# A change to a kernel

A Trainium2 kernel in Tile for eight cores. Each change is traced through the code before it is run; then its result is given, and at the end why.

## The inputs

From the reference program:

~~~python
kernel_name = 'mk_adaln_d1_jaxref_r8_ed7e6e'
~~~

The reference program's inputs, by name, type and shape, before any split over the cores:

~~~text
L0_attn_x: bfloat16 [16, 512, 128]
L0_attn_norm_g: bfloat16 [128]
L0_attn_norm_b: bfloat16 [128]
L0_attn_f_Win: bfloat16 [512, 128]
L0_attn_f_convw: bfloat16 [256, 1, 4]
L0_attn_f_convb: bfloat16 [256]
L0_attn_f_Wx: bfloat16 [40, 256]
L0_attn_f_Wdt: bfloat16 [256, 8]
L0_attn_f_bdt: bfloat16 [256]
L0_attn_f_Alog: bfloat16 [256, 16]
L0_attn_f_D: bfloat16 [256]
L0_attn_f_Wout: bfloat16 [128, 256]
L0_attn_b_Win: bfloat16 [512, 128]
L0_attn_b_convw: bfloat16 [256, 1, 4]
L0_attn_b_convb: bfloat16 [256]
L0_attn_b_Wx: bfloat16 [40, 256]
L0_attn_b_Wdt: bfloat16 [256, 8]
L0_attn_b_bdt: bfloat16 [256]
L0_attn_b_Alog: bfloat16 [256, 16]
L0_attn_b_D: bfloat16 [256]
L0_attn_b_Wout: bfloat16 [128, 256]
L0_ffn_gate_w: bfloat16 [128, 8]
L0_ffn_ew1: bfloat16 [8, 128, 256]
L0_ffn_ew2: bfloat16 [8, 128, 256]
L0_ffn_ew3: bfloat16 [8, 256, 128]
L0_ffn_sw1: bfloat16 [128, 256]
L0_ffn_sw2: bfloat16 [128, 256]
L0_ffn_sw3: bfloat16 [256, 128]
L0_c: bfloat16 [16, 128]
L0_wmod: bfloat16 [128, 768]
~~~

## The kernel

This version passes the check below.

~~~python
import concourse.bass as bass
import concourse.tile as tile
from concourse import mybir
F32 = mybir.dt.float32
BF = mybir.dt.bfloat16
ALU = mybir.AluOpType
ACT = mybir.ActivationFunctionType
ET = mybir.EngineType
PSUM = bass.MemoryType.PSUM
SH = ("core_a", "core_b", "hbm")
DIRS = ("f", "b")
LA = 18
NH = 3
ND = 6
def input_shard_spec():
    return {"L0_attn_x": (SH, None, None), "L0_c": (SH, None)}
def kernel(tc, ins, outs):
    with (
        tc.tile_pool(name="cst", bufs=1) as cst,
        tc.tile_pool(name="wk", bufs=2) as wk,
        tc.tile_pool(name="pb", bufs=3, space=PSUM) as pbp,
        tc.tile_pool(name="py", bufs=2, space=PSUM) as pyp,
        tc.tile_pool(name="pa", bufs=1, space=PSUM) as pap,
        tc.tile_pool(name="pm", bufs=2, space=PSUM) as pmp,
        tc.tile_pool(name="dr", bufs=1, space=bass.MemoryType.DRAM) as drp,
        tc.manual_schedule(engines={ET.Activation, ET.DVE, ET.Pool, ET.PE}),
    ):
        body(tc, ins, outs, cst, wk, pbp, pyp, pap, pmp, drp)
def body(tc, ins, outs, cst, wk, pbp, pyp, pap, pmp, drp):
    nc = tc.nc
    out = outs[0]
    nd = ins["L0_attn_x"]
    V, S, P, PE = nc.vector, nc.scalar, nc.gpsimd, nc.tensor
    def pm(dtype=F32, n=512):
        return pmp.tile([128, n], dtype, name="pm", tag="pm")
    def pb_(dtype=F32, n=512):
        return pbp.tile([128, n], dtype, name="pb", tag="pb")
    xs = [cst.tile([128, 4, 128], BF, name=f"xs{b}") for b in range(2)]
    def load_x(eng, b):
        eng.dma_start(xs[b][:].rearrange("p (c j) d -> p c j d", c=2), nd[b].rearrange("(c p j) d -> p c j d", c=2, p=128))
    cT = cst.tile([128, 2], BF, name="cT")
    nc.sync.dma_start(cT[:], ins["L0_c"][:, :].rearrange("b k -> k b"))
    load_x(nc.sync, 0)
    wmod = cst.tile([128, 768], BF, name="wmod")
    S.dma_start(wmod[:], ins["L0_wmod"][:, :])
    W = {}
    def load_win(eng, z):
        p = f"L0_attn_{z}_"
        w = W[z] = {}
        w["Win"] = cst.tile([128, 4, 128], BF, name=f"Win{z}")
        eng.dma_start(w["Win"][:], ins[p + "Win"][:, :].rearrange("(c e) d -> e c d", e=128))
        sm = w["sm"] = cst.tile([128, 2, 23], BF, name=f"sm{z}")
        eng.dma_start(sm[:, :, 0:4], ins[p + "convw"][:, :, :].rearrange("(h p) o j -> p h (o j)", p=128))
    def load_w(eng, z, skip):
        if not skip:
            load_win(eng, z)
        p = f"L0_attn_{z}_"
        w = W[z]
        sm = w["sm"]
        eng.dma_start(sm[:, :, 4:5], ins[p + "convb"][:].rearrange("(h p o) -> p h o", p=128, o=1))
        w["Wx"] = cst.tile([40, 256], BF, name=f"Wx{z}")
        eng.dma_start(w["Wx"][:], ins[p + "Wx"][:, :])
        w["Wdt"] = cst.tile([128, 2, 8], BF, name=f"Wdt{z}")
        eng.dma_start(w["Wdt"][:], ins[p + "Wdt"][:, :].rearrange("(h p) r -> p h r", p=128))
        eng.dma_start(sm[:, :, 5:6], ins[p + "bdt"][:].rearrange("(h p o) -> p h o", p=128, o=1))
        eng.dma_start(sm[:, :, 6:7], ins[p + "D"][:].rearrange("(h p o) -> p h o", p=128, o=1))
        eng.dma_start(sm[:, :, 7:23], ins[p + "Alog"][:, :].rearrange("(h p) n -> p h n", p=128))
    ngb = cst.tile([128, 2], BF, name="ngb")
    load_w(nc.sync, "f", 0)
    P.dma_start(ngb[:, 0:1], ins["L0_attn_norm_g"][:].rearrange("(p o) -> p o", o=1))
    P.dma_start(ngb[:, 1:2], ins["L0_attn_norm_b"][:].rearrange("(p o) -> p o", o=1))
    load_x(nc.sync, 1)
    ones = cst.tile([128, 4], BF, name="ones")
    V.memset(ones[:], 1.0)
    one32 = cst.tile([128, 1], F32, name="one32")
    V.memset(one32[:], 1.0)
    idb = cst.tile([128, 128], BF, name="idb")
    idf = cst.tile([128, 128], F32, name="idf")
    def diag(o, i, n):
        P.affine_select(
            out=o, in_=i.unsqueeze(2).to_broadcast([128, n, 128]), pattern=[[0, n], [-1, 128]],
            base=0, channel_multiplier=1, compare_op=ALU.is_equal, fill=0.0)
    diag(idb[:].unsqueeze(1), ones[:, 0:1], 1)
    mhalf = cst.tile([128, 8], F32, name="mhalf")
    V.memset(mhalf[:], -0.5)
    ngf = cst.tile([128, 2], F32, name="ngf")
    xnT = [cst.tile([128, 518], BF, name=f"xnT{b}") for b in range(2)]
    for b in range(2):
        P.memset(xnT[b][:, 0:3], 0.0)
        P.memset(xnT[b][:, 515:518], 0.0)
    one_r = cst.tile([1, 128], BF, name="one_r")
    V.memset(one_r[:], 1.0)
    inc_r = cst.tile([1, 384], BF, name="inc_r")
    V.memset(inc_r[:], 0.0)
    V.memset(inc_r[:, 128:256], 1.0)
    sc = cst.tile([128, 2], F32, name="sc")
    S.activation(sc[:], mhalf[:, 0:2], ACT.Silu)
    S.activation(sc[:], cT[:], ACT.Silu)
    load_win(S, "b")
    load_w(nc.sync, "b", 1)
    s2 = cst.tile([128, 2, 2], BF, name="s2")
    scb = [cst.tile([128, 2, 128], BF, name=f"scb{b}") for b in range(2)]
    mod = cst.tile([128, 2, 768], F32, name="mod")
    def mod_s():
        V.tensor_copy(s2[:, 0], sc[:])
        V.tensor_tensor(out=s2[:, 1], in0=sc[:], in1=s2[:, 0], op=ALU.subtract)
        for b in range(2):
            V.tensor_copy(scb[b][:], s2[:, :, b].unsqueeze(2).to_broadcast([128, 2, 128]))
    def mod_mm(b, q, pool=pm):
        ps = pool()
        PE.matmul(ps[:, 0:384], lhsT=one_r[:], rhs=inc_r[:], start=True, stop=False)
        for i in range(2):
            PE.matmul(ps[:, 0:384], lhsT=scb[b][:, i, :], rhs=wmod[:, q * 384:(q + 1) * 384], start=False, stop=(i == 1))
        S.activation(mod[:, b, q * 384:(q + 1) * 384], ps[:, 0:384], ACT.Copy)
    def M(b, i):
        return mod[:, b, i * 128:(i + 1) * 128]
    def bc4(b, i):
        return M(b, i).unsqueeze(1).to_broadcast([128, 4, 128])
    def gates():
        g = mod[:].rearrange("p b (i d) -> p b i d", i=6)[:, :, 2::3, :]
        sg = wk.tile([128, 2, 2, 128], F32, name="sg", bufs=1)
        ng = wk.tile([128, 2, 2, 128], F32, name="ng", bufs=1)
        V.tensor_scalar(out=sg[:], in0=g, scalar1=0.0, scalar2=2.0, op0=ALU.is_ge, op1=ALU.mult)
        V.tensor_scalar(out=ng[:], in0=g, scalar1=-1.0, scalar2=0.25, op0=ALU.mult, op1=ALU.max)
        V.tensor_tensor(out=ng[:], in0=ng[:], in1=g, op=ALU.max)
        V.scalar_tensor_tensor(out=g, in0=sg[:], scalar=-1.0, in1=ng[:], op0=ALU.add, op1=ALU.mult)
    def stats(src, nj=4):
        st = wk.tile([128, 4, 6], F32, name="st")
        mv = wk.tile([128, 4, 2], F32, name="mv")
        rs = wk.tile([128, 4], F32, name="rs")
        for j in range(nj):
            V.bn_stats(out=st[:, j, :], in_=src[:, j, :])
        for j in range(nj):
            V.bn_aggr(out=mv[:, j, :], in_=st[:, j, :])
        V.tensor_scalar_add(rs[:, 0:nj], mv[:, 0:nj, 1], 1e-5)
        P.tensor_tensor(out=rs[:, 0:nj], in0=rs[:, 0:nj], in1=mhalf[:, 0:nj], op=ALU.pow)
        return mv, rs
    def apply(dst, src, b, isc, ish, mv, rs, nj=4):
        for j in range(nj):
            V.scalar_tensor_tensor(out=dst[:, j, :], in0=src[:, j, :], scalar=mv[:, j, 0:1], in1=M(b, isc), op0=ALU.subtract, op1=ALU.mult)
        for j in range(nj):
            V.scalar_tensor_tensor(out=dst[:, j, :], in0=dst[:, j, :], scalar=rs[:, j:j + 1], in1=M(b, ish), op0=ALU.mult, op1=ALU.add)
    xg = [cst.tile([128, 4, 128], F32, name=f"xg{b}") for b in range(2)]
    hs = {}
    sts = {}
    def norm1s(b):
        sts[b] = stats(xs[b])
    def norm1a(b):
        h = hs[b] = wk.tile([128, 4, 128], F32, name="h")
        apply(h, xs[b], b, 1, 0, *sts[b])
        sts[b] = stats(h)
    def norm2a(b):
        h = hs[b]
        xh = wk.tile([128, 4, 128], BF, name="xh", bufs=1)
        mv, rs = sts[b]
        for j in range(4):
            V.tensor_scalar(out=xh[:, j, :], in0=h[:, j, :], scalar1=mv[:, j, 0:1], scalar2=rs[:, j:j + 1], op0=ALU.subtract, op1=ALU.mult)
        sts[b, 0] = xh
    def norm2t(b):
        ps = sts[b, 1] = pm(BF)
        for j in range(4):
            PE.transpose(ps[:, j * 128:(j + 1) * 128], sts[b, 0][:, j, :], idb[:])
    def norm2b(b):
        S.activation(
            xnT[b][:, 3:515].rearrange("d (c p j) -> d c j p", c=2, j=2),
            sts[b, 1][:].rearrange("d (c j p) -> d c j p", c=2, j=2), ACT.Identity, scale=ngf[:, 0:1], bias=ngf[:, 1:2])
    def norm_x(b):
        P.tensor_tensor(out=xg[b][:], in0=hs[b][:], in1=bc4(b, 2), op=ALU.mult)
        P.tensor_tensor(out=xg[b][:], in0=xg[b][:], in1=xs[b][:], op=ALU.add)
    def prep_s(z):
        smf = W[z]["smf"] = cst.tile([128, 2, 23], F32, name=f"smf{z}")
        V.tensor_copy(smf[:, :, 0:5], W[z]["sm"][:, :, 0:5])
    def prep_s2(z):
        V.tensor_copy(W[z]["smf"][:, :, 5:23], W[z]["sm"][:, :, 5:23])
    def prep_d(z):
        w = W[z]
        for hf in range(2):
            dw = w["dw", hf] = wk.tile([128, 4, 128], BF, name="dw")
            diag(dw[:], w["smf"][:, hf, 0:4], 4)
    def prep_w(z):
        w = W[z]
        WT = w["WT"] = cst.tile([128, 2, 4, 128], BF, name=f"WT{z}")
        for hf in range(2):
            ps = pb_()
            for j in range(4):
                PE.matmul(ps[:, j * 128:(j + 1) * 128], lhsT=w["Win"][:, hf, :], rhs=w["dw", hf][:, j, :], start=True, stop=True)
            S.activation(WT[:, hf], ps[:].rearrange("p (j e) -> p j e", j=4), ACT.Copy)
    def prep_x(z):
        w = W[z]
        ps = pm(BF)
        for hf in range(2):
            PE.transpose(ps[:, hf * 40:(hf + 1) * 40], w["Wx"][:, hf * 128:(hf + 1) * 128], idb[0:40, 0:40])
        for hf in range(2):
            PE.transpose(ps[0:8, 128 + hf * 128:256 + hf * 128], w["Wdt"][:, hf, :], idb[:])
        WxT = w["WxT"] = cst.tile([128, 2, 40], BF, name=f"WxT{z}")
        WdT = w["WdT"] = cst.tile([8, 256], BF, name=f"WdT{z}")
        S.activation(WxT[:].rearrange("p h r -> p (h r)"), ps[:, 0:80], ACT.Copy)
        S.activation(WdT[:], ps[0:8, 128:384], ACT.Copy)
        ps = pm(BF)
        for hf in range(2):
            PE.transpose(ps[:, hf * 128:(hf + 1) * 128], w["Win"][:, 2 + hf, :], idb[:])
        WzT = w["WzT"] = cst.tile([128, 256], BF, name=f"WzT{z}")
        S.activation(WzT[:], ps[:, 0:256], ACT.Copy)
    def prep_D(z):
        dD = W[z]["dD"] = cst.tile([128, 2, 128], BF, name=f"dD{z}")
        diag(dD[:], W[z]["smf"][:, :, 6], 2)
    def prep_wout(z):
        w = W[z]
        Wout = cst.tile([128, 256], BF, name=f"Wout{z}")
        nc.sync.dma_start(Wout[:], ins[f"L0_attn_{z}_Wout"][:, :])
        ps = pm(BF)
        for hf in range(2):
            PE.transpose(ps[:, hf * 128:(hf + 1) * 128], Wout[:, hf * 128:(hf + 1) * 128], idb[:])
        WoT = cst.tile([128, 256], BF, name=f"WoT{z}")
        S.activation(WoT[:], ps[:, 0:256], ACT.Copy)
        w["WoG"] = [cst.tile([128, 2, 128], BF, name=f"WoG{z}{b}") for b in range(2)]
        for b in range(2):
            P.tensor_tensor(out=w["WoG"][b][:], in0=WoT[:].rearrange("p (h d) -> p h d", h=2),
                            in1=M(b, 2).unsqueeze(1).to_broadcast([128, 2, 128]), op=ALU.mult)
    u = [[cst.tile([128, 2, 512], BF, name=f"u{b}{zi}") for zi in range(2)] for b in range(2)]
    zs = [[cst.tile([128, 2, 512], BF, name=f"zs{b}{zi}") for zi in range(2)] for b in range(2)]
    def in_u(b, zi, hf, pool=pm):
        w = W[DIRS[zi]]
        ps = pool()
        for j in range(4):
            s = j if zi == 0 else 6 - j
            PE.matmul(ps[:], lhsT=w["WT"][:, hf, j, :], rhs=xnT[b][:, s:s + 512], start=(j == 0), stop=(j == 3))
        S.activation(u[b][zi][:, hf], ps[:], ACT.Silu, bias=w["smf"][:, hf, 4:5])
    def in_z(b, zi, hf, pool=pm):
        w = W[DIRS[zi]]
        ps = pool()
        PE.matmul(ps[:], lhsT=w["WzT"][:, hf * 128:(hf + 1) * 128], rhs=xnT[b][:, 3:515], start=True, stop=True)
        S.activation(zs[b][zi][:, hf], ps[:], ACT.Silu)
    dts = {}
    Bg = {}
    Cg = {}
    Cbt = {}
    xds = {}
    A = [cst.tile([128, 2, 16], F32, name=f"A{zi}") for zi in range(2)]
    cdr = drp.tile([2, 2, 16, 512], BF, name="cdr")
    def xproj(b, zi):
        w = W[DIRS[zi]]
        uu = u[b][zi]
        ps = pm()
        for hf in range(2):
            PE.matmul(ps[0:40, :], lhsT=w["WxT"][:, hf, :], rhs=uu[:, hf, :], start=(hf == 0), stop=(hf == 1))
        xds[b, zi, 1] = ps
        ps = xds[b, zi, 2] = pm()
        for tt in range(4):
            for hf in range(2):
                PE.matmul(ps[:, tt * 32:(tt + 1) * 32], lhsT=uu[:, hf, tt * 128:(tt + 1) * 128],
                          rhs=w["WxT"][:, hf, 8:40], start=(hf == 0), stop=(hf == 1))
    def xproj_e(b, zi):
        xd = xds[b, zi] = wk.tile([40, 512], BF, name="xd")
        V.tensor_copy(xd[:], xds[b, zi, 1][0:40, :])
        nc.sync.dma_start(cdr[zi, b], xd[24:40, :])
        ps = xds[b, zi, 2]
        pv = ps[:, 0:128].rearrange("p (t n) -> p t n", t=4)
        bg = Bg[b, zi] = wk.tile([128, 4, 4, 4], BF, name="Bg")
        V.tensor_copy(bg[:].rearrange("p g t n -> p t g n"), pv[:, :, 0:16].rearrange("p t (g n) -> p t g n", g=4))
        cg = Cg[b, zi] = wk.tile([128, 4, 4], BF, name="Cg")
        if cpath(b, zi, 0):
            V.tensor_copy(cg[:], pv[:, :, 16::4])
    def cpath(b, zi, g):
        return b == 1
    def load_C(b, zi, g):
        Cb = Cbt[b, zi, g] = cst.tile([128, 4, 512], BF, name="Cb", tag="Cb", bufs=4)
        f = 1 if cpath(b, zi, g) else 0
        nc.sync.dma_start(Cb[:, f:4], cdr[zi, b, 4 * g + f:4 * g + 4].unsqueeze(0).to_broadcast([128, 4 - f, 512]))
    def dtproj(b, zi, hf):
        w = W[DIRS[zi]]
        if hf == 0:
            dts[b, zi] = cst.tile([128, 2, 512], F32, name="dt", tag="dt", bufs=3)
        ps = pm()
        PE.matmul(ps[:], lhsT=w["WdT"][:, hf * 128:(hf + 1) * 128], rhs=xds[b, zi][0:8, :], start=True, stop=True)
        S.activation(dts[b, zi][:, hf], ps[:], ACT.Softplus, bias=w["smf"][:, hf, 5:6])
    dgt = {}
    duT = {}
    pys = {}
    a_t = {}
    b_t = {}
    hh_t = {}
    units = []
    for b in range(2):
        units += [(b, 0, 0, 0, 512), (b, 0, 1, 0, 512)]
        units += [(b, 1, hf, lo, lo + 256) for lo in (256, 0) for hf in range(2)]
    NK = 16 * len(units)
    T = []
    for k in range(NK):
        T.append(0.0 if k == 0 else T[-1] + (units[(k - 1) // 16][4] - units[(k - 1) // 16][3]) / 512)
    kp = [[cst.tile([128, 16], F32, name=f"kp{b}{hf}") for hf in range(2)] for b in range(2)]
    zdr = drp.tile([5, 128, 128, 16], BF, name="zdr")
    def zero_diag():
        zt = cst.tile([128, 128, 16], BF, name="dgt", tag="dgt", bufs=ND)
        V.memset(zt[:], 0.0)
        for g in range(5):
            nc.sync.dma_start(zdr[g], zt[:])
    def diag_bc(b, zi, g):
        t = cst.tile([128, 128, 16], BF, name="dgt", tag="dgt", bufs=ND)
        src = (Bg[b, zi][:, g] if g < 4 else Cg[b, zi][:]).rearrange("p t n -> p (t n)")
        if (b, zi) == (0, 0):
            tv = t[:].rearrange("p e r -> p (e r)").rearrange("p (r e) -> p r e", r=16)
            diag(tv, src, 16)
            dgt[b, zi, g] = lambda tt, q, tv=tv: tv[:, tt * 4 + q, :]
        else:
            dgt[b, zi, g] = lambda tt, q, t=t: t[:, :, tt * 4 + q]
            base = zdr[g]
            dd = bass.AP(tensor=base.tensor, offset=base.offset, ap=[[129 * 16, 128], [1, 16]])
            nc.sync.dma_start(dd, src)
            nc.sync.dma_start(t[:], zdr[g])
    def prep_unit(b, zi, hf):
        du = duT[b, zi, hf, 0] = wk.tile([128, 512], BF, name="du", bufs=1)
        (V if (b, zi, hf) == (0, 0, 0) else P).tensor_tensor(out=du[:], in0=dts[b, zi][:, hf], in1=u[b][zi][:, hf], op=ALU.mult)
    def prep_unit_t(b, zi, hf):
        du = duT[b, zi, hf, 0]
        ps = pm(BF)
        for tt in range(4):
            PE.transpose(ps[:, tt * 128:(tt + 1) * 128], du[:, tt * 128:(tt + 1) * 128], idb[:])
        t = duT[b, zi, hf] = wk.tile([128, 512], BF, name="duT")
        S.activation(t[:], ps[:], ACT.Copy)
    def loc(k):
        ui, n = divmod(k, 16)
        b, zi, hf, lo, hi = units[ui]
        return ui, n, b, zi, hf, lo, hi, n // 4, n % 4
    def tile_of(k):
        ui, n = divmod(k, 16)
        half = units[ui][4] - units[ui][3] == 256
        return (ui, n // 2 if half else n), half
    def emit_a(k):
        ui, n, b, zi, hf, lo, hi, g, q = loc(k)
        (_, i), half = tile_of(k)
        if not half or n % 2 == 0:
            t = cst.tile([128, 512], BF, name="a", tag="a", bufs=LA + 2)
            a_t["t"] = t
        v = a_t["t"][:, (n % 2) * 256:(n % 2) * 256 + 256] if half else a_t["t"][:]
        a_t[k] = v
        S.activation(v, dts[b, zi][:, hf, lo:hi], ACT.Exp, scale=A[zi][:, hf, n:n + 1])
    def pb_mm(k):
        ui, n, b, zi, hf, lo, hi, g, q = loc(k)
        pb = b_t[k] = pb_()
        for tt in range(lo // 128, hi // 128):
            PE.matmul(pb[:, tt * 128 - lo:(tt + 1) * 128 - lo], lhsT=duT[b, zi, hf][:, tt * 128:(tt + 1) * 128], rhs=dgt[b, zi, g](tt, q), start=True, stop=True)
    def scan(k):
        ui, n, b, zi, hf, lo, hi, g, q = loc(k)
        w = hi - lo
        if q == 0:
            hh_t[ui, g, 0] = wk.tile([128, 512], BF, name="hq")
            dst = hh_t[ui, g, 0][:, :w]
        else:
            if q == 1:
                hh_t[ui, g] = wk.tile([128, 3, 512], BF, name="hh", bufs=NH)
            dst = hh_t[ui, g][:, q - 1, :w]
        a, pb = a_t[k], b_t[k][:, :w]
        if zi == 0:
            V.tensor_tensor_scan(out=dst, data0=a, data1=pb, initial=0.0, op0=ALU.mult, op1=ALU.add)
        else:
            ini = 0.0 if hi == 512 else kp[b][hf][:, n:n + 1]
            V.tensor_tensor_scan(out=dst[:, ::-1], data0=a[:, ::-1], data1=pb[:, ::-1], initial=ini, op0=ALU.mult, op1=ALU.add)
    def carry(k):
        ui, n, b, zi, hf, lo, hi, g, q = loc(k)
        if zi == 1 and lo == 256:
            if q == 0:
                P.tensor_copy(kp[b][hf][:, n:n + 1], hh_t[ui, g, 0][:, 0:1])
            elif q == 3:
                P.tensor_copy(kp[b][hf][:, n - 2:n + 1], hh_t[ui, g][:, :, 0])
    def c_trans(k):
        ui, n, b, zi, hf, lo, hi, g, q = loc(k)
        w = hi - lo
        if n == 0:
            pys[ui] = pyp.tile([128, 512], F32, name="py")
            PE.matmul(pys[ui][:, :w], lhsT=W[DIRS[zi]]["dD"][:, hf, :], rhs=u[b][zi][:, hf, lo:hi], start=True, stop=False, skip_group_check=True)
        hqT = hh_t[ui, g, 1] = wk.tile([128, 512], BF, name="hqT")
        if not cpath(b, zi, g):
            P.tensor_tensor(out=hqT[:, :w], in0=hh_t[ui, g, 0][:, :w], in1=Cbt[b, zi, g][:, 0, lo:hi], op=ALU.mult)
            return
        ps = pm(BF)
        for tt in range(w // 128):
            PE.transpose(ps[:, tt * 128:(tt + 1) * 128], hh_t[ui, g, 0][:, tt * 128:(tt + 1) * 128], idb[:])
        S.activation(hqT[:, :w], ps[:, :w], ACT.Copy)
    def c_mm(k):
        ui, n, b, zi, hf, lo, hi, g, q = loc(k)
        w = hi - lo
        hqT = hh_t[ui, g, 1]
        if not cpath(b, zi, g):
            PE.matmul(pys[ui][:, :w], lhsT=idb[:], rhs=hqT[:, :w], start=False, stop=False, skip_group_check=True)
            return
        for tt in range(w // 128):
            PE.matmul(pys[ui][:, tt * 128:(tt + 1) * 128], lhsT=hqT[:, tt * 128:(tt + 1) * 128], rhs=dgt[b, zi, 4](lo // 128 + tt, g), start=False, stop=False, skip_group_check=True)
    def h_c(k):
        ui, n, b, zi, hf, lo, hi, g, q = loc(k)
        w = hi - lo
        hc = hh_t[ui, g, 2] = wk.tile([128, 3, 512], BF, name="hc")
        eng = V if k == NK - 1 else P
        eng.tensor_tensor(out=hc[:, :, :w], in0=hh_t[ui, g][:, :, :w], in1=Cbt[b, zi, g][:, 1:4, lo:hi], op=ALU.mult)
    def n_sum(k):
        ui, n, b, zi, hf, lo, hi, g, q = loc(k)
        w = hi - lo
        for i in range(3):
            PE.matmul(pys[ui][:, :w], lhsT=idb[:], rhs=hh_t[ui, g, 2][:, i, :w], start=False, stop=(g == 3 and i == 2), skip_group_check=True)
    def fin_unit(ui):
        b, zi, hf, lo, hi = units[ui]
        V.tensor_tensor(out=zs[b][zi][:, hf, lo:hi], in0=zs[b][zi][:, hf, lo:hi], in1=pys[ui][:, :hi - lo], op=ALU.mult)
    acc_bf = [cst.tile([128, 4, 128], BF, name=f"acc{b}") for b in range(2)]
    gw = cst.tile([128, 8], BF, name="gw")
    w1 = cst.tile([128, 9, 256], BF, name="w1")
    w2 = cst.tile([128, 9, 256], BF, name="w2")
    w3 = cst.tile([128, 9, 2, 128], BF, name="w3")
    EX = (8, 0, 1, 2, 3, 4, 5, 6, 7)
    def load_moe():
        e = nc.sync
        e.dma_start(gw[:], ins["L0_ffn_gate_w"][:, :])
        e.dma_start(w1[:, 8, :], ins["L0_ffn_sw1"][:, :])
        e.dma_start(w2[:, 8, :], ins["L0_ffn_sw2"][:, :])
        e.dma_start(w3[:, 8, :, :], ins["L0_ffn_sw3"][:, :].rearrange("(k h) d -> h k d", h=128))
        e.dma_start(w1[:, 0:8, :], ins["L0_ffn_ew1"][:, :, :].rearrange("e d h -> d e h"))
        e.dma_start(w2[:, 0:8, :], ins["L0_ffn_ew2"][:, :, :].rearrange("e d h -> d e h"))
        for kk in range(2):
            e.dma_start(w3[:, 0:8, kk, :], ins["L0_ffn_ew3"][:, kk * 128:(kk + 1) * 128, :].rearrange("e h d -> h e d"))
    class Post:
        def __init__(self, b, c):
            self.b, self.c = b, c
            self.sl, self.x2 = {}, {}
        def bc(self, i, n=2):
            return M(self.b, i).unsqueeze(1).to_broadcast([128, n, 128])
        def outproj(self):
            b, c = self.b, self.c
            ps = self.ps = pm()
            for j in range(2):
                for zi, z in enumerate(DIRS):
                    for hf in range(2):
                        PE.matmul(ps[:, j * 128:(j + 1) * 128], lhsT=zs[b][zi][:, hf, c * 256 + j:(c + 1) * 256:2], rhs=W[z]["WoG"][b][:, hf, :],
                                  start=(zi == 0 and hf == 0), stop=(zi == 1 and hf == 1))
        def add_x1(self):
            x1 = self.x1 = xg[self.b][:, 2 * self.c:2 * self.c + 2]
            V.tensor_tensor(out=x1, in0=x1, in1=self.ps[:, 0:256].rearrange("p (j d) -> p j d", j=2), op=ALU.add)
            self.st = stats(x1, 2)
        def norm(self):
            h2 = self.h2 = wk.tile([128, 2, 128], F32, name="h2", bufs=1)
            apply(h2, self.x1, self.b, 4, 3, *self.st, nj=2)
            self.h2b = wk.tile([128, 2, 128], BF, name="h2b")
            P.tensor_copy(self.h2b[:], h2[:])
        def trans(self):
            ps = self.ps = pm()
            for j in range(2):
                PE.transpose(ps[:, j * 128:(j + 1) * 128], self.h2[:, j, :], idf[:])
        def evac(self):
            self.hT = wk.tile([128, 256], BF, name="hT")
            S.activation(self.hT[:], self.ps[:, 0:256], ACT.Copy)
        def low(self):
            self.lT = wk.tile([128, 256], BF, name="lT", bufs=1)
            V.tensor_tensor(out=self.lT[:], in0=self.ps[:, 0:256], in1=self.hT[:], op=ALU.subtract)
        def logits(self):
            ps = self.ps2 = pm()
            for j in range(2):
                PE.matmul(ps[:, j * 8:(j + 1) * 8], lhsT=self.hT[:, j * 128:(j + 1) * 128], rhs=gw[:], start=True, stop=False)
                PE.matmul(ps[:, j * 8:(j + 1) * 8], lhsT=self.lT[:, j * 128:(j + 1) * 128], rhs=gw[:], start=False, stop=True)
        def gate_a(self):
            lg = self.lg = wk.tile([128, 2, 8], F32, name="lg", bufs=1)
            V.tensor_copy(lg[:].rearrange("p j e -> p (j e)"), self.ps2[:, 0:16])
            mx = self.mx = wk.tile([128, 2, 8], F32, name="mx", bufs=1)
            for j in range(2):
                V.max(out=mx[:, j, :], in_=lg[:, j, :])
            th = self.th = wk.tile([128, 2], F32, name="th", bufs=1)
            V.tensor_tensor(out=th[:], in0=mx[:, :, 0], in1=mx[:, :, 1], op=ALU.subtract)
            S.activation(th[:], th[:], ACT.Tanh, scale=0.5)
        def gate_b(self):
            lg, mx, th = self.lg, self.mx, self.th
            wg = self.wg = wk.tile([128, 2, 8], F32, name="wg")
            p2 = wk.tile([128, 2], F32, name="p2", bufs=1)
            m1 = wk.tile([128, 2, 8], F32, name="m1", bufs=1)
            m2 = wk.tile([128, 2, 8], F32, name="m2", bufs=1)
            b8 = lambda t: t.unsqueeze(2).to_broadcast([128, 2, 8])
            V.tensor_tensor(out=m1[:], in0=lg[:], in1=b8(mx[:, :, 0]), op=ALU.is_ge)
            V.tensor_tensor(out=m2[:], in0=lg[:], in1=b8(mx[:, :, 1]), op=ALU.is_ge)
            V.tensor_scalar(out=p2[:], in0=th[:], scalar1=-0.5, scalar2=0.5, op0=ALU.mult, op1=ALU.add)
            V.tensor_tensor(out=m1[:], in0=m1[:], in1=b8(th[:]), op=ALU.mult)
            V.tensor_tensor(out=m2[:], in0=m2[:], in1=b8(p2[:]), op=ALU.mult)
            V.tensor_tensor(out=wg[:], in0=m1[:], in1=m2[:], op=ALU.add)
            self.dg = {}
            self.xsT = wk.tile([128, 8, 256], BF, name="xsT", bufs=1)
        def route_d(self, j):
            dg = self.dg[j] = wk.tile([128, 8, 128], BF, name="dgw")
            diag(dg[:], self.wg[:, j, :], 8)
        def route(self, j, e4, pool, eng):
            ps = pool()
            for e in range(4):
                PE.matmul(ps[:, e * 128:(e + 1) * 128], lhsT=self.h2b[:, j, :], rhs=self.dg[j][:, e4 * 4 + e, :], start=True, stop=True)
            o, i = self.xsT[:, e4 * 4:e4 * 4 + 4, j * 128:(j + 1) * 128], ps[:].rearrange("p (e t) -> p e t", e=4)
            if eng is V:
                V.tensor_copy(o, i)
            else:
                S.activation(o, i, ACT.Copy)
        def ex_1(self, e, pool, dst=None):
            ps = pool()
            for hf in range(2):
                PE.matmul(ps[:, hf * 256:(hf + 1) * 256], lhsT=w1[:, e, hf * 128:(hf + 1) * 128], rhs=self.hT[:], start=True, stop=True)
            self.sl[e] = wk.tile([128, 512], BF, name="sl", bufs=3)[:] if dst is None else dst
            S.activation(self.sl[e], ps[:], ACT.Silu)
        def ex_2(self, e, pool, evac):
            ps = pool()
            for hf in range(2):
                PE.matmul(ps[:, hf * 256:(hf + 1) * 256], lhsT=w2[:, e, hf * 128:(hf + 1) * 128],
                          rhs=self.hT[:] if e == 8 else self.xsT[:, e], start=True, stop=True)
            self.x2[e] = ps[:]
            if evac:
                self.x2[e] = wk.tile([128, 512], BF, name="x2")[:]
                S.activation(self.x2[e], ps[:], ACT.Copy)
        def ex_p(self, e):
            V.tensor_tensor(out=self.sl[e], in0=self.sl[e], in1=self.x2[e], op=ALU.mult)
        def ex_3(self, e):
            if e == 8:
                self.acc = pap.tile([128, 512], F32, name="pa")
            for hf in range(2):
                for j in range(2):
                    PE.matmul(self.acc[:, j * 128:(j + 1) * 128], lhsT=self.sl[e][:, hf * 256 + j * 128:hf * 256 + (j + 1) * 128], rhs=w3[:, e, hf, :],
                              start=(e == 8 and j == 0 and hf == 0), stop=(e == 7 and hf == 1), skip_group_check=True)
        def finish(self):
            o1 = wk.tile([128, 2, 128], F32, name="o1", bufs=1)
            V.tensor_tensor(out=o1[:], in0=self.bc(5), in1=self.acc[:, 0:256].rearrange("p (j d) -> p j d", j=2), op=ALU.mult)
            V.tensor_tensor(out=acc_bf[self.b][:, 2 * self.c:2 * self.c + 2], in0=o1[:], in1=self.x1, op=ALU.add)
        def gather(self):
            b, c = self.b, self.c
            every = cst.tile([128, 8, 256], BF, name="dgt", tag="dgt", bufs=ND)
            with tc.collective(replica_groups=[list(range(8))], shared_outs=[every[:]], sems=1) as cc:
                (recv,) = cc.sems
                cc.remote_dma_broadcast_einops(every[:], acc_bf[b][:, 2 * c:2 * c + 2].rearrange("p j d -> p (j d)"), remote_sem=recv, repeat="R p f -> S p R f")
                cc.wait_inc(recv, 16, acquire=[every[:]])
            nc.sync.dma_start(
                out=out[:, :, :].rearrange("(r b) (c p j) d -> b c p r (j d)", b=2, c=2, p=128)[b, c], in_=every[:])
    mod_s()
    norm1s(0)
    mod_mm(0, 0, pb_)
    prep_s("f")
    prep_d("f")
    prep_x("f")
    norm1a(0)
    prep_w("f")
    V.tensor_copy(ngf[:], ngb[:])
    prep_s2("f")
    S.activation(A[0][:], W["f"]["smf"][:, :, 7:23], ACT.Exp)
    S.activation(sc[:], sc[:], ACT.Silu)
    norm2a(0)
    norm2t(0)
    norm2b(0)
    in_u(0, 0, 0, pb_)
    in_u(0, 0, 1, pb_)
    V.tensor_scalar(out=A[0][:], in0=A[0][:], scalar1=-1.0, scalar2=None, op0=ALU.mult)
    prep_s("b")
    prep_s2("b")
    norm1s(1)
    prep_D("f")
    prep_d("b")
    mod_mm(1, 0)
    norm1a(1)
    xproj(0, 0)
    xproj_e(0, 0)
    for g in range(4):
        load_C(0, 0, g)
    prep_w("b")
    diag_bc(0, 0, 0)
    norm2a(1)
    dtproj(0, 0, 0)
    dtproj(0, 0, 1)
    prep_unit(0, 0, 0)
    prep_unit_t(0, 0, 0)
    norm2t(1)
    norm2b(1)
    diag_bc(0, 0, 1)
    prep_D("b")
    side = {}
    hold = []
    def kat(k, f, *a):
        side.setdefault(min(k, NK + 11), []).append(lambda: f(*a))
    def at(t, f, *a):
        k = next((i for i in range(NK) if T[i] >= t - 1e-6), NK + int(2 * (t - 128)))
        kat(k, f, *a)
    def hat(t, f, *a):
        at(t, f, *a)
        hold.append((t, t + 0.99))
    def A_b():
        S.activation(A[1][:], W["b"]["smf"][:, :, 7:23], ACT.Exp)
    def A_bn():
        V.tensor_scalar(out=A[1][:], in0=A[1][:], scalar1=-1.0, scalar2=None, op0=ALU.mult)
    def pa_():
        return pap.tile([128, 512], F32, name="pa")
    at(0, zero_diag)
    at(2, load_moe)
    at(3, diag_bc, 0, 0, 2)
    at(5, prep_x, "b")
    at(6, mod_mm, 0, 1)
    at(7, diag_bc, 0, 0, 3)
    at(7, mod_mm, 1, 1)
    at(8, A_b)
    at(10, A_bn)
    hat(9, in_u, 0, 1, 0)
    hat(10, in_u, 0, 1, 1, pa_)
    hat(10, in_z, 0, 0, 0)
    hat(11, in_u, 1, 0, 0)
    hat(11, in_z, 0, 0, 1, pa_)
    hat(12, in_u, 1, 0, 1)
    hat(13, in_u, 1, 1, 0, pa_)
    hat(14, in_u, 1, 1, 1)
    at(13, xproj, 0, 1)
    at(14, xproj_e, 0, 1)
    at(15, xproj, 1, 0)
    at(16, xproj_e, 1, 0)
    hat(17, dtproj, 0, 1, 0)
    hat(17, dtproj, 0, 1, 1)
    hat(18, dtproj, 1, 0, 0)
    hat(18, dtproj, 1, 0, 1)
    at(24, gates)
    at(27, prep_wout, "f")
    at(28, norm_x, 0)
    at(29, prep_wout, "b")
    at(30, norm_x, 1)
    at(31, lambda: diag(idf[:].unsqueeze(1), one32[:, 0:1], 1))
    for i, (b, zi, hf) in enumerate([(0, 1, 0), (0, 1, 1), (1, 0, 0), (1, 0, 1), (1, 1, 0), (1, 1, 1)]):
        hat(36 + i // 2, in_z, b, zi, hf)
    at(44, xproj, 1, 1)
    at(45, xproj_e, 1, 1)
    hat(52, dtproj, 1, 1, 0)
    hat(52, dtproj, 1, 1, 1)
    for t, (b, zi, hf) in ((10, (0, 0, 1)), (26, (0, 1, 0)), (33, (0, 1, 1)), (58, (1, 0, 0)), (69, (1, 0, 1)), (88, (1, 1, 0)), (97, (1, 1, 1))):
        at(t, prep_unit, b, zi, hf)
        at(t + 2, prep_unit_t, b, zi, hf)
    for (b, zi), ts in (((0, 1), (20, 24, 28, 32)), ((1, 0), (52, 58, 60, 62)), ((1, 1), (83, 88, 92, 96))):
        for g in range(4):
            at(ts[g], load_C, b, zi, g)
            at(ts[g], diag_bc, b, zi, g)
            if g == 0 and cpath(b, zi, 0):
                at(ts[0] + 1, diag_bc, b, zi, 4)
    def post(b, c, t, d, te, de):
        p = Post(b, c)
        for dt_, f in ((0, p.outproj), (1, p.add_x1), (3.5, p.norm), (5, p.trans), (5.5, p.evac), (6.5, p.low), (7, p.logits), (8.5, p.gate_a), (10, p.gate_b)):
            at(t + d * dt_, f)
        for j in range(2):
            at(t + d * (10.5 + j), p.route_d, j)
            for e4 in range(2):
                at(t + d * (13.5 + 1.5 * j + e4), p.route, j, e4, pm, S)
        for i, e in enumerate(EX):
            at(te + de * i, p.ex_1, e, pm)
            at(te + de * i, p.ex_2, e, pm, True)
            at(te + de * i + 2, p.ex_p, e)
            at(te + de * i + 3, p.ex_3, e)
        hold.append((te, te + 9 * de))
        at(te + de * 8 + 5, p.finish)
        at(te + de * 8 + 6, p.gather)
    post(0, 1, 53, 1, 70, 0.9)
    post(0, 0, 69, 1, 88, 0.9)
    p1 = Post(1, 1)
    t = 116.5
    for dt_, f in ((0, p1.outproj), (1, p1.add_x1), (3.5, p1.norm), (5, p1.trans), (5.5, p1.evac), (6.5, p1.low), (7, p1.logits), (8.5, p1.gate_a), (10, p1.gate_b)):
        at(t + dt_, f)
    for j in range(2):
        at(t + 10.5, p1.route_d, j)
    ka = 0
    tiles = {}
    for k in range(NK):
        tiles.setdefault(tile_of(k)[0], len(tiles))
    def tid(k):
        return tiles[tile_of(k)[0]]
    def emit(lim):
        nonlocal ka
        if ka < NK and tid(ka) <= lim:
            emit_a(ka)
            ka += 1
    for _ in range(3):
        emit(99)
    pb_mm(0)
    pb_mm(1)
    def K(t):
        return next((i for i in range(NK) if T[i] >= t - 1e-6), NK + int(2 * (t - 128)))
    nsum_at = {}
    for ui, (b, zi, hf, lo, hi) in enumerate(units):
        full = hi - lo == 512
        for k in range(16 * ui + 3, 16 * ui + 16, 4):
            nsum_at.setdefault(K(T[k] + (6 if full else 3.5)), []).append(k)
        if ui < len(units) - 1:
            kat(K(T[16 * ui + 15] + (8 if full else 4.5)), fin_unit, ui)
    for k in range(NK + 12):
        if k < NK and not any(h <= T[k] < h2 for h, h2 in hold):
            for _ in range(2):
                emit(tid(k) + LA)
        if k + 2 < NK:
            pb_mm(k + 2)
        if k < NK:
            scan(k)
            carry(k)
            if k % 4 == 3:
                h_c(k)
        if k >= 1 and (k - 1) % 4 == 0 and k - 1 < NK:
            c_trans(k - 1)
        if k >= 4 and (k - 4) % 4 == 0 and k - 4 < NK:
            c_mm(k - 4)
        for kk in nsum_at.get(k, ()):
            if kk < NK - 8:
                n_sum(kk)
        for f in side.get(k, ()):
            f()
        if k == NK:
            n_sum(NK - 5)
            n_sum(NK - 1)
            break
    done = NK
    p0 = Post(1, 0)
    def rest(lo_, hi_):
        for k in range(lo_, hi_):
            for f in side.get(k, ()):
                f()
    rest(NK + 1, NK + 12)
    fin_unit(len(units) - 1)
    p0.outproj()
    p0.add_x1()
    def py_():
        return pyp.tile([128, 512], F32, name="py")
    def sl_tile():
        return cst.tile([128, 512], BF, name="a", tag="a", bufs=LA + 2)[:]
    def finish_experts(p, pool1):
        for i in range(len(EX) + 2):
            if i < len(EX):
                p.ex_2(EX[i], pm if i % 2 else py_, i % 2 == 0)
            if 1 <= i <= len(EX):
                p.ex_p(EX[i - 1])
            if i >= 2:
                p.ex_3(EX[i - 2])
    for e in EX:
        p1.ex_1(e, pb_, sl_tile())
    for j in range(2):
        p1.route(j, 0, pm, S)
        p1.route(j, 1, pm, V)
    p0.norm()
    finish_experts(p1, pb_)
    p0.trans()
    p0.evac()
    p0.low()
    p1.finish()
    p1.gather()
    p0.logits()
    p0.gate_a()
    p0.gate_b()
    for j in range(2):
        p0.route_d(j)
    for e in EX:
        p0.ex_1(e, pb_, sl_tile())
    for j in range(2):
        p0.route(j, 0, pm, S)
        p0.route(j, 1, pm, V)
    finish_experts(p0, pb_)
    p0.finish()
    p0.gather()
~~~

## The check

Each version is built for the chip and then run in the instruction-level simulator with its race detector on. The run must end, and the outputs must be finite and agree with the reference within bounds. A version can fail by a data race, a semaphore race, a deadlock, NaN or inf, wrong values, a read of memory that it has not written, or a refusal by the build. The simulator fills memory that was never written with NaN and refuses most reads of bytes that still belong to an earlier tile. Tile gives a tile its slot at its first write; tiles of one tag take their slots in the order in which the code first writes them, while other ready work may be reordered; a deadlock over slots is found when the kernel is built.

## Change 1, to the kernel above

~~~diff
--- before.py
+++ after.py
@@ -12,6 +12,7 @@
 LA = 18
 NH = 3
 ND = 6
+CH = ()
 def input_shard_spec():
     return {"L0_attn_x": (SH, None, None), "L0_c": (SH, None)}
 def kernel(tc, ins, outs):
@@ -283,7 +284,10 @@
     units = []
     for b in range(2):
         units += [(b, 0, 0, 0, 512), (b, 0, 1, 0, 512)]
-        units += [(b, 1, hf, lo, lo + 256) for lo in (256, 0) for hf in range(2)]
+        if b in CH:
+            units += [(b, 1, hf, lo, lo + 256) for lo in (256, 0) for hf in range(2)]
+        else:
+            units += [(b, 1, 0, 0, 512), (b, 1, 1, 0, 512)]
     NK = 16 * len(units)
     T = []
     for k in range(NK):
@@ -358,7 +362,7 @@
             V.tensor_tensor_scan(out=dst[:, ::-1], data0=a[:, ::-1], data1=pb[:, ::-1], initial=ini, op0=ALU.mult, op1=ALU.add)
     def carry(k):
         ui, n, b, zi, hf, lo, hi, g, q = loc(k)
-        if zi == 1 and lo == 256:
+        if lo == 256:
             if q == 0:
                 P.tensor_copy(kp[b][hf][:, n:n + 1], hh_t[ui, g, 0][:, 0:1])
             elif q == 3:
@@ -507,9 +511,9 @@
                 S.activation(self.x2[e], ps[:], ACT.Copy)
         def ex_p(self, e):
             V.tensor_tensor(out=self.sl[e], in0=self.sl[e], in1=self.x2[e], op=ALU.mult)
-        def ex_3(self, e):
+        def ex_3(self, e, pool=None):
             if e == 8:
-                self.acc = pap.tile([128, 512], F32, name="pa")
+                self.acc = (pool or pa_)()
             for hf in range(2):
                 for j in range(2):
                     PE.matmul(self.acc[:, j * 128:(j + 1) * 128], lhsT=self.sl[e][:, hf * 256 + j * 128:hf * 256 + (j + 1) * 128], rhs=w3[:, e, hf, :],
@@ -620,10 +624,10 @@
     at(45, xproj_e, 1, 1)
     hat(52, dtproj, 1, 1, 0)
     hat(52, dtproj, 1, 1, 1)
-    for t, (b, zi, hf) in ((10, (0, 0, 1)), (26, (0, 1, 0)), (33, (0, 1, 1)), (58, (1, 0, 0)), (69, (1, 0, 1)), (88, (1, 1, 0)), (97, (1, 1, 1))):
+    for t, (b, zi, hf) in ((10, (0, 0, 1)), (26, (0, 1, 0)), (42, (0, 1, 1)), (58, (1, 0, 0)), (74, (1, 0, 1)), (90, (1, 1, 0)), (106, (1, 1, 1))):
         at(t, prep_unit, b, zi, hf)
         at(t + 2, prep_unit_t, b, zi, hf)
-    for (b, zi), ts in (((0, 1), (20, 24, 28, 32)), ((1, 0), (52, 58, 60, 62)), ((1, 1), (83, 88, 92, 96))):
+    for (b, zi), ts in (((0, 1), (20, 24, 28, 32)), ((1, 0), (52, 56, 60, 64)), ((1, 1), (84, 88, 92, 96))):
         for g in range(4):
             at(ts[g], load_C, b, zi, g)
             at(ts[g], diag_bc, b, zi, g)
@@ -645,14 +649,8 @@
         hold.append((te, te + 9 * de))
         at(te + de * 8 + 5, p.finish)
         at(te + de * 8 + 6, p.gather)
-    post(0, 1, 53, 1, 70, 0.9)
-    post(0, 0, 69, 1, 88, 0.9)
-    p1 = Post(1, 1)
-    t = 116.5
-    for dt_, f in ((0, p1.outproj), (1, p1.add_x1), (3.5, p1.norm), (5, p1.trans), (5.5, p1.evac), (6.5, p1.low), (7, p1.logits), (8.5, p1.gate_a), (10, p1.gate_b)):
-        at(t + dt_, f)
-    for j in range(2):
-        at(t + 10.5, p1.route_d, j)
+    post(0, 1, 74, 1, 91, 0.9)
+    post(0, 0, 80, 1, 107, 0.9)
     ka = 0
     tiles = {}
     for k in range(NK):
@@ -701,50 +699,72 @@
             n_sum(NK - 5)
             n_sum(NK - 1)
             break
-    done = NK
-    p0 = Post(1, 0)
-    def rest(lo_, hi_):
-        for k in range(lo_, hi_):
-            for f in side.get(k, ()):
-                f()
-    rest(NK + 1, NK + 12)
-    fin_unit(len(units) - 1)
-    p0.outproj()
-    p0.add_x1()
     def py_():
         return pyp.tile([128, 512], F32, name="py")
     def sl_tile():
         return cst.tile([128, 512], BF, name="a", tag="a", bufs=LA + 2)[:]
-    def finish_experts(p, pool1):
-        for i in range(len(EX) + 2):
-            if i < len(EX):
-                p.ex_2(EX[i], pm if i % 2 else py_, i % 2 == 0)
-            if 1 <= i <= len(EX):
-                p.ex_p(EX[i - 1])
-            if i >= 2:
-                p.ex_3(EX[i - 2])
-    for e in EX:
-        p1.ex_1(e, pb_, sl_tile())
+    for k in range(NK + 1, NK + 12):
+        for f in side.get(k, ()):
+            f()
+    fin_unit(len(units) - 1)
+    X, Y = Post(1, 0), Post(1, 1)
+    X.outproj()
+    X.add_x1()
+    Y.outproj()
+    Y.add_x1()
+    X.norm()
+    X.trans()
+    X.evac()
+    Y.norm()
+    X.low()
+    Y.trans()
+    Y.evac()
+    X.ex_1(8, pb_, sl_tile())
+    X.logits()
+    X.gate_a()
+    Y.low()
+    Y.logits()
+    X.ex_1(0, pb_, sl_tile())
+    X.ex_1(1, pb_, sl_tile())
+    X.gate_b()
+    X.route_d(0)
+    X.route_d(1)
+    Y.gate_a()
+    X.ex_2(8, py_, False)
+    X.ex_p(8)
+    Y.ex_1(8, pb_, sl_tile())
+    X.ex_1(2, pb_, sl_tile())
+    Y.gate_b()
+    X.ex_3(8)
+    Y.ex_2(8, py_, False)
+    Y.ex_p(8)
     for j in range(2):
-        p1.route(j, 0, pm, S)
-        p1.route(j, 1, pm, V)
-    p0.norm()
-    finish_experts(p1, pb_)
-    p0.trans()
-    p0.evac()
-    p0.low()
-    p1.finish()
-    p1.gather()
-    p0.logits()
-    p0.gate_a()
-    p0.gate_b()
+        X.route(j, 0, pm, S)
+        X.route(j, 1, pm, V)
     for j in range(2):
-        p0.route_d(j)
-    for e in EX:
-        p0.ex_1(e, pb_, sl_tile())
-    for j in range(2):
-        p0.route(j, 0, pm, S)
-        p0.route(j, 1, pm, V)
-    finish_experts(p0, pb_)
-    p0.finish()
-    p0.gather()
+        Y.route_d(j)
+    first = [(X, 3), (X, 4), (X, 5), (X, 6), (X, 7)] + [(Y, e) for e in range(8)]
+    second = [(X, e) for e in range(8)] + [(Y, e) for e in range(8)]
+    def emit_first():
+        if first:
+            p, e = first.pop(0)
+            p.ex_1(e, pb_, sl_tile())
+    Y.ex_3(8, py_)
+    for i in range(len(second) + 2):
+        if i < len(second):
+            p, e = second[i]
+            p.ex_2(e, pm, False)
+        emit_first()
+        if 1 <= i <= len(second):
+            p, e = second[i - 1]
+            p.ex_p(e)
+        if i >= 2:
+            p, e = second[i - 2]
+            p.ex_3(e)
+            if e == 7:
+                p.finish()
+                p.gather()
+        if i in (2, 4):
+            j = i // 2 - 1
+            Y.route(j, 0, py_, S)
+            Y.route(j, 1, py_, S)
~~~

### Trace

1. Hunks in order.
 - `CH = ()`: new constant.
 - `units`: `b in CH` is never true, so the backward units become `(b, 1, hf, 0, 512)`. There are 8 units of 512, and this sets NK, T and the `a` slots.
 - `carry`: the test becomes `lo == 256`, which governs the writes of kp.
 - `ex_3`: the accumulator pool is selectable between tags pa and py.
 - `prep_unit`, `load_C` and `diag_bc` times move: tags du, duT, Cb, dgt.
 - Posts move to (74, te 91) and (80, te 107), and the old p1 block goes: tags pm, h2, lT, lg, xsT, dgw, sl, x2.
 - Tail rewritten: X and Y interleave over pb, pm, py, pa, `a` and xsT.

2. Units. All 8 widths are 512, so NK = 128 and T[k] = k. `half` is always False in `tile_of`, so `emit_a` makes one tile per k. In `scan`, hi = 512 gives `ini = 0.0`, so kp is never read. `carry` never runs, since every lo is 0. The reverse scan over `[:, ::-1]` of the full 512 needs no carry, so removing the chunks leaves the values alone.

3. Moved prep_unit. Unit 3 (k 48..63) has du at 42 and duT at 44, and its first `pb_mm(48)` is emitted at k = 46. Unit 5 has 74/76 against k = 78, unit 6 has 90/92 against 94, unit 7 has 106/108 against 110. duT has two slots; the tile written at 76 takes unit 3's slot, which is last read by `pb_mm(63)` at k = 61. Written in time.

4. dgt times. For (1,0), g1..g3 arrive at 56, 60, 64, and unit 4's first `pb_mm` for them is emitted at k = 66, 70, 74. For (1,1), g0 arrives at 84 and is first needed at k = 94; g3 arrives at 96 and is needed at k = 106. The six slots at 96 can hold the five (1,1) tiles, because `(1,0)` g1..g3 are dead after `pb_mm(95)` at k = 93. No shortage shows here.

5. `outproj` of the first post at k = 74 needs `fin_unit(3)`, placed at K(63 + 8) = 71. That comes first in code, so both posts of b = 0 read finished zs.

6. Post A = (0,1), t = 74: outproj 74, add_x1 75, norm 78, trans 79, evac 80, low 81, logits 81, gate_a 83, gate_b 84, route_d 85 and 86, routes at 88, 89, 89, 90. Post B = (0,0), t = 80: outproj 80, add_x1 81, norm 84, trans 85, evac 86, low 87, logits 87, gate_a 89, gate_b 90, route_d 91 and 92, routes at 94, 95, 95, 96. Do the single-slot tags collide? h2: A's last read is at 79 and B's write at 84. lT: 81 against 87. lg: 84 against 89. dgw has two slots, A's reads end at 90 and B's writes start at 91. These hold.

7. pm near 80: A's `trans` tile (79) lives until `low` (81), and B's `outproj` takes the second slot at 80. `c_trans(80)`, emitted at k = 81, wants a third pm tile and waits for `low` on VectorE. That sits behind `scan(81)`, whose `pb_mm(81)` was emitted at k = 79, ahead of the waiting transpose. PE therefore gets its slot.

8. xsT: `self.xsT = wk.tile([128, 8, 256], BF, name="xsT", bufs=1)`, one slot shared by all Posts. A's tile is written by its routes at 88..90. It is read by A's `ex_2` through `rhs=self.hT[:] if e == 8 else self.xsT[:, e]`. With te = 91 and de = 0.9, the expert steps i = 0..8 fall at k = 91, 92, 93, 94, 95, 96, 97, 98, 99. The last read, e = 7, is at k = 99.

9. B's first xsT write is `S.activation(o, i, ACT.Copy)` in `route(0, 0, pm, S)` at k = 94. It needs the slot released by A's `ex_2(7)`, emitted at k = 99. Before the change the routes of the second post began at 82.5 while the first post's experts ended at 77.2, so this overlap is new.

10. Can A's remaining experts finish while B's copy waits? At k = 94, A's i = 3 runs first in the side list (its post was registered first), then B's route(0,0) puts matmuls into a pm tile, call it R0. R0 is freed only by the blocked copy. At k = 95 A's i = 4 emits `ex_1` into a pm tile (evacuated by an ACT Silu) and then `ex_2` into another (evacuated by an ACT Copy). pm has `bufs=2`. Code order on ACT, which `manual_schedule` names, places that Silu behind the blocked copy; the Trainium skill's architecture page also gives each engine its own instruction stream, and its PSUM page says ScalarE's queue is strict FIFO. So R0 and the Silu's tile hold both pm slots, and `ex_2(3)` on PE cannot get one. A's xsT is never released.

11. Would the cycle vanish if the scheduler moved ready ACT work ahead of the blocked copy? Then i = 4 could run through the one remaining pm slot. After it at k = 95 comes B's route(0,1), a pm tile R1 whose evacuation also writes B's xsT. R0 and R1 now occupy both pm slots. Tiles of one tag are first written in code order, so B's route(1,0) at 95 and A's `ex_1`/`ex_2` for i = 5..8 stand behind them with no slot. `ex_2(7)` still cannot run, and the cycle closes either way.

12. Tail, briefly. `Y.ex_3(8, py_)` keeps one of two py slots until Y finishes. At i = 2, `Y.route(0, 0, py_, S)` takes the other, and its copy writes Y's xsT, which waits for X's `ex_2(7)` at i = 7. `Y.route(0, 1, py_, S)` then wants a third py slot on PE, ahead of X's `ex_2(3)`. That is a second cycle of the same kind. `pa_` is defined in body before any `ex_3` call, so the new name resolves.

13. Forecast: the unit, carry and prep moves look sound, and no earlier read of unwritten bytes shows. The deciding fault is the single xsT slot: B's routing copy at k = 94 waits for A's `ex_2(7)` at k = 99, which waits for pm slots that only B's copies can free. This holds with and without reordering, so the build should report a deadlock over slots.

Verdict before the run: it deadlocks (chance of passing: 4 in 100).

### Result

The version deadlocked.

~~~text
concourse.bass_interp.DeadlockException: Deadlock detected!
Tile xsT_1953 (needed by I-2064, InstActivation from kernel.py::496) is waiting for a slot of tag 'xsT' (without tag= or offset=, a tile's tag is its name) of pool 'wk' (bufs=1); all of that tag's slots are held by xsT_1799.
Tile pm_2083 (needed by I-2084, InstMatmult from kernel.py::506) is waiting for a slot of tag 'pm' (without tag= or offset=, a tile's tag is its name) of pool 'pm' (bufs=2); all of that tag's slots are held by pm_2059, pm_2078.
If the tiles on a line above must be live at the same time, raise bufs= for their tag or give some of them another tag.
Core 0, ins I-2082, InstActivation from kernel.py::502 deadlocked waiting for instruction I-2064, InstActivation from kernel.py::496 to start in instruction I-2082
Core 0, ins I-2085, InstMatmult from kernel.py::506 deadlocked waiting for instruction I-2084, InstMatmult from kernel.py::506 to start in instruction I-2085
Core 0, ins I-2087, InstActivation from kernel.py::511 deadlocked waiting for instruction I-2084, InstMatmult from kernel.py::506 to complete in instruction I-2087
Core 0, ins I-2087, InstActivation from kernel.py::511 deadlocked waiting for instruction I-2085, InstMatmult from kernel.py::506 to complete in instruction I-2087
Core 0, ins I-2087, InstActivation from kernel.py::511 deadlocked waiting for instruction I-2082, InstActivation from kernel.py::502 to start in instruction I-2087
Core 0, ins I-2089, InstMatmult from kernel.py::491 deadlocked waiting for instruction I-2084, InstMatmult from kernel.py::506 to start in instruction I-2089
Core 0, ins I-2089, InstMatmult from kernel.py::491 deadlocked waiting for instruction I-2085, InstMatmult from kernel.py::506 to start in instruction I-2089
Core 0, ins I-2090, InstMatmult from kernel.py::491 deadlocked waiting for instruction I-2089, InstMatmult from kernel.py::491 to start in instruction I-2090
[cut]
~~~

## Trying a fix

Steps 8 to 10 found it: I-2064 needs xsT_1953 while xsT_1799 holds the slot; pm_2059 and pm_2078 hold pm, stopping I-2084's pm_2083. Two xsT slots keep both posts' placement and also cover step 12's X and Y, since only two such tiles overlap.

~~~diff
--- before.py
+++ after.py
@@ -482,5 +482,5 @@
             V.tensor_tensor(out=wg[:], in0=m1[:], in1=m2[:], op=ALU.add)
             self.dg = {}
-            self.xsT = wk.tile([128, 8, 256], BF, name="xsT", bufs=1)
+            self.xsT = wk.tile([128, 8, 256], BF, name="xsT", bufs=2)
         def route_d(self, j):
             dg = self.dg[j] = wk.tile([128, 8, 128], BF, name="dgw")
~~~

B's first routing copy no longer waits for A's experts, so its pm tile is freed at once; in the tail, Y's copy takes the slot that B left, and py keeps turning over. The second slot costs 4096 bytes per partition; a count of the printed SBUF tiles gives roughly 195,000 bytes of about 208 KiB, so it should fit. A fault hidden behind the deadlock, in the new tail, remains the main risk. Chance of passing: 88 in 100.

The patched version passed the check.

The run confirms that two xsT slots free both the loop and the rewritten tail, and that the extra 4096 bytes per partition fit; the forecast's 195,000-byte total stays an estimate. It was not run on a chip. The patch cures the fault and adds no order: no overlap and no part of the change is given up, only SBUF. Step 12's place is mended by the same line, though no run tested the tail alone.

## Why change 1 failed

A slot passes on only after the old tile's last reader, and here that reader stands behind the new tile's writer.

In the kernel before the change, the same `bufs=1` was protected by order: the first post's experts ended at 77.2, before the second post's routes at 82.5, and `finish_experts(p1, pb_)` preceded p0's routes.

On a chip. The build stops while the instructions are being ordered, so no program exists and nothing reaches a chip.

The trace in hindsight. The forecast was right. Steps 8 to 10 decided it, and the patched version passed with nothing but the slot count changed.

Step 13 is false where it says pm slots "that only B's copies can free": one slot, likely pm_2078, is A's own `ex_1` tile, freed by its Silu, as step 10 had it.

The failing run shows that ScalarE kept code order here. Step 11's reordered case was not run. Step 12's tail ring was never reached with one slot; with two, the tail ran to its end.

To carry over. When a change moves two software-pipelined stages closer together, compare, for every tag with fewer slots than the tiles that would then be live together, the earlier stage's last read with the later stage's first write, then check whether the engines and PSUM slots in between let that last read be issued.
